# Reordering the feed-forward tail: adapter products, last row transposes and output products interleaved on the tensor, scalar and vector engines

A Trainium2 kernel in raw Bass, reviewed for correctness before it was run.

## The reference

~~~python
import numpy as np
import jax
import jax.numpy as jnp
def _softmax(x, axis=-1):
    return jax.nn.softmax(x, axis=axis)
def _gelu(x):
    return jax.nn.gelu(x, approximate=True)
def _silu(x):
    return jax.nn.silu(x)
def _sigmoid(x):
    return jax.nn.sigmoid(x)
def _layernorm(x, axis=-1, eps=1e-05):
    m = jnp.mean(x, axis=axis, keepdims=True)
    v = jnp.var(x, axis=axis, keepdims=True)
    return (x - m) / jnp.sqrt(v + eps)
def _scatter_add(tgt, idx, src, axis=0):
    return tgt.at[idx].add(src)
def _segment_sum(src, seg, n):
    return jax.ops.segment_sum(src, seg, n)
kernel_name = 'mk_decoder_preln_d1_seqx_r8_8c12b9'
def setup_inputs(seed: int=0):
    np.random.seed(seed)
    _w = jnp.asarray
    def _rec_inputs():
        import jax
        import jax.numpy as jnp
        _rk = jax.random.key(seed)
        x = 7.22e-05 + 1 * jax.random.normal(jax.random.fold_in(_rk, 1), (8, 128, 512), jnp.float32)
        _lenS = 128 - jax.random.randint(jax.random.fold_in(_rk, 7), (8,), 0, max(1, 128 // 4) + 1, jnp.int32)
        _lenS2 = 128 - jax.random.randint(jax.random.fold_in(_rk, 8), (8,), 0, max(1, 128 // 4) + 1, jnp.int32)
        _ctx_4096P = jax.random.normal(jax.random.fold_in(_rk, 11), (8, 16, 512), jnp.float32)
        _ctx_4096c = jax.random.dirichlet(jax.random.fold_in(_rk, 511), 0.3 * jnp.ones((16,), jnp.float32), (8, 128))
        _ctx_4096t = jnp.einsum('bsk,bkd->bsd', _ctx_4096c, _ctx_4096P)
        _ctx_4096t = _ctx_4096t * jax.lax.rsqrt(jnp.mean(jnp.square(_ctx_4096t)) + 1e-12) * 0.953939
        ctx_4096 = 4.13588e-05 + 0.999923 * (_ctx_4096t + 0.3 * jax.random.normal(jax.random.fold_in(_rk, 611), (8, 128, 512), jnp.float32))
        _validS = jnp.arange(128)[None, :] < _lenS[:, None]
        _validS2 = jnp.arange(128)[None, :] < _lenS2[:, None]
        _causal = jnp.tril(jnp.ones((128, 128), dtype=bool))
        mask_BxSxS2_bk0 = jnp.logical_not(jnp.broadcast_to(_validS2[:, None, :], (8, 128, 128)))
        return (x, ctx_4096, mask_BxSxS2_bk0)
    x, ctx_4096, mask_BxSxS2_bk0 = _rec_inputs()
    def _L0_attn_setup():
        import math
        import jax, jax.numpy as jnp
        import numpy as np
        B, T, E = (2, 256, 512)
        H, HKV = (32, 8)
        DH = E // H
        G = H // HKV
        ROPE_THETA = 500000.0
        ROPE_FACTOR = 32.0
        HI_FREQ_FACTOR = 4.0
        LO_FREQ_FACTOR = 1.0
        ORIG_CTX = 1024
        def _rope_cos_sin(t_len):
            inv_freq = 1.0 / ROPE_THETA ** (jnp.arange(0, DH, 2, dtype=jnp.float32) / DH)
            wavelen = 2.0 * math.pi / inv_freq
            cut_lo = ORIG_CTX / HI_FREQ_FACTOR
            cut_hi = ORIG_CTX / LO_FREQ_FACTOR
            inv_freq = jnp.where(wavelen > cut_hi, inv_freq / ROPE_FACTOR, inv_freq)
            smooth = (ORIG_CTX / wavelen - LO_FREQ_FACTOR) / (HI_FREQ_FACTOR - LO_FREQ_FACTOR)
            smoothed = (1.0 - smooth) * inv_freq / ROPE_FACTOR + smooth * inv_freq
            is_medium = ~(wavelen < cut_hi) & ~(wavelen > cut_lo)
            inv_freq = jnp.where(is_medium, smoothed, inv_freq)
            pos = jnp.arange(t_len, dtype=jnp.float32)
            freqs = pos[:, None] * inv_freq[None, :]
            emb = jnp.concatenate([freqs, freqs], axis=-1)
            return (jnp.cos(emb), jnp.sin(emb))
        def _rotate_half(x):
            x1, x2 = jnp.split(x, 2, axis=-1)
            return jnp.concatenate([-x2, x1], axis=-1)
        key = jax.random.key(seed)
        kx, kq, kk, kv, ko = jax.random.split(key, 5)
        w = lambda k, shape: jax.random.normal(k, shape, jnp.float32) * 0.02
        return {'x': jax.random.normal(kx, (B, T, E), jnp.float32), 'Wq': w(kq, (E, E)), 'Wk': w(kk, (HKV * DH, E)), 'Wv': w(kv, (HKV * DH, E)), 'Wo': w(ko, (E, E))}
    _L0_attn_all = _L0_attn_setup()
    _L0_attn_in = {k: v for k, v in _L0_attn_all.items() if k in ('Wq', 'Wk', 'Wv', 'Wo')}
    del _L0_attn_all
    def _L0_xattn_setup():
        import jax, jax.numpy as jnp
        import numpy as np
        B, LQ, LK, D, H, DH = (2, 128, 128, 512, 32, 128)
        EPS = 1e-05
        def _rmsnorm(x, weight):
            var = jnp.mean(jnp.square(x), axis=-1, keepdims=True)
            return x * jax.lax.rsqrt(var + EPS) * weight
        key = jax.random.key(seed)
        ks = jax.random.split(key, 8)
        scale = 0.02
        return {'hidden_states': jax.random.normal(ks[0], (B, LQ, D), jnp.float32), 'key_value_states': jax.random.normal(ks[1], (B, LK, D), jnp.float32), 'attention_mask': jax.random.randint(ks[2], (B, LQ, LK), 0, 2) > 0, 'position_bias': jax.random.normal(ks[3], (H, LQ, LK), jnp.float32), 'ln_weight': jnp.ones((D,), jnp.float32), 'w_q': jax.random.normal(ks[4], (H * DH, D), jnp.float32) * scale, 'w_k': jax.random.normal(ks[5], (H * DH, D), jnp.float32) * scale, 'w_v': jax.random.normal(ks[6], (H * DH, D), jnp.float32) * scale, 'w_out': jax.random.normal(ks[7], (D, H * DH), jnp.float32) * scale}
    _L0_xattn_all = _L0_xattn_setup()
    _L0_xattn_in = {k: v for k, v in _L0_xattn_all.items() if k in ('position_bias', 'ln_weight', 'w_q', 'w_k', 'w_v', 'w_out')}
    del _L0_xattn_all
    def _L0_ffn_setup():
        import jax, jax.numpy as jnp
        import numpy as np
        LORA_RANK = 16
        LORA_ALPHA = 16
        LORA_SCALE = LORA_ALPHA / LORA_RANK
        key = jax.random.key(seed)
        k1, k2, k3, k4, k5 = jax.random.split(key, 5)
        B, S, D_IN, D_OUT, N_LORA, R = (8, 256, 512, 512, 3, LORA_RANK)
        std = 1.0 / np.sqrt(D_IN)
        x = jax.random.normal(k1, (B, S, D_IN), dtype=jnp.float32)
        weight = jax.random.truncated_normal(k2, -3.0, 3.0, (D_OUT, D_IN), dtype=jnp.float32) * std
        bias = jax.random.normal(k3, (D_OUT,), dtype=jnp.float32) * 0.01
        lora_A = jax.random.normal(k4, (N_LORA, R, D_IN), dtype=jnp.float32) * std
        lora_B = jax.random.normal(k5, (N_LORA, D_OUT, R), dtype=jnp.float32) * 0.02
        lora_start_indices = jnp.arange(4, dtype=jnp.int64) * 2
        return {'x': x, 'weight': weight, 'bias': bias, 'lora_A': lora_A, 'lora_B': lora_B, 'lora_start_indices': lora_start_indices}
    _L0_ffn_all = _L0_ffn_setup()
    _L0_ffn_in = {k: v for k, v in _L0_ffn_all.items() if k in ('weight', 'bias', 'lora_A', 'lora_B', 'lora_start_indices')}
    del _L0_ffn_all
    return {'x': x, 'ctx_4096': ctx_4096, 'mask_BxSxS2_bk0': mask_BxSxS2_bk0, 'L0_attn_Wq': _L0_attn_in['Wq'], 'L0_attn_Wk': _L0_attn_in['Wk'], 'L0_attn_Wv': _L0_attn_in['Wv'], 'L0_attn_Wo': _L0_attn_in['Wo'], 'L0_xattn_position_bias': _L0_xattn_in['position_bias'], 'L0_xattn_ln_weight': _L0_xattn_in['ln_weight'], 'L0_xattn_w_q': _L0_xattn_in['w_q'], 'L0_xattn_w_k': _L0_xattn_in['w_k'], 'L0_xattn_w_v': _L0_xattn_in['w_v'], 'L0_xattn_w_out': _L0_xattn_in['w_out'], 'L0_ffn_weight': _L0_ffn_in['weight'], 'L0_ffn_bias': _L0_ffn_in['bias'], 'L0_ffn_lora_A': _L0_ffn_in['lora_A'], 'L0_ffn_lora_B': _L0_ffn_in['lora_B'], 'L0_ffn_lora_start_indices': _L0_ffn_in['lora_start_indices']}
def reference(x, ctx_4096, mask_BxSxS2_bk0, L0_attn_Wq, L0_attn_Wk, L0_attn_Wv, L0_attn_Wo, L0_xattn_position_bias, L0_xattn_ln_weight, L0_xattn_w_q, L0_xattn_w_k, L0_xattn_w_v, L0_xattn_w_out, L0_ffn_weight, L0_ffn_bias, L0_ffn_lora_A, L0_ffn_lora_B, L0_ffn_lora_start_indices):
    import jax
    import jax.numpy as jnp
    def _L0_attn_ref(x, Wq, Wk, Wv, Wo):
        import math
        import jax, jax.numpy as jnp
        import numpy as np
        B, T, E = (2, 256, 512)
        H, HKV = (32, 8)
        DH = E // H
        G = H // HKV
        ROPE_THETA = 500000.0
        ROPE_FACTOR = 32.0
        HI_FREQ_FACTOR = 4.0
        LO_FREQ_FACTOR = 1.0
        ORIG_CTX = 1024
        def _rope_cos_sin(t_len):
            inv_freq = 1.0 / ROPE_THETA ** (jnp.arange(0, DH, 2, dtype=jnp.float32) / DH)
            wavelen = 2.0 * math.pi / inv_freq
            cut_lo = ORIG_CTX / HI_FREQ_FACTOR
            cut_hi = ORIG_CTX / LO_FREQ_FACTOR
            inv_freq = jnp.where(wavelen > cut_hi, inv_freq / ROPE_FACTOR, inv_freq)
            smooth = (ORIG_CTX / wavelen - LO_FREQ_FACTOR) / (HI_FREQ_FACTOR - LO_FREQ_FACTOR)
            smoothed = (1.0 - smooth) * inv_freq / ROPE_FACTOR + smooth * inv_freq
            is_medium = ~(wavelen < cut_hi) & ~(wavelen > cut_lo)
            inv_freq = jnp.where(is_medium, smoothed, inv_freq)
            pos = jnp.arange(t_len, dtype=jnp.float32)
            freqs = pos[:, None] * inv_freq[None, :]
            emb = jnp.concatenate([freqs, freqs], axis=-1)
            return (jnp.cos(emb), jnp.sin(emb))
        def _rotate_half(x):
            x1, x2 = jnp.split(x, 2, axis=-1)
            return jnp.concatenate([-x2, x1], axis=-1)
        b, t, _ = x.shape
        q = (x @ Wq.T).reshape(b, t, H, DH).transpose(0, 2, 1, 3)
        k = (x @ Wk.T).reshape(b, t, HKV, DH).transpose(0, 2, 1, 3)
        v = (x @ Wv.T).reshape(b, t, HKV, DH).transpose(0, 2, 1, 3)
        cos, sin = _rope_cos_sin(t)
        cos = cos.astype(x.dtype)[None, None]
        sin = sin.astype(x.dtype)[None, None]
        q = q * cos + _rotate_half(q) * sin
        k = k * cos + _rotate_half(k) * sin
        qg = q.reshape(b, HKV, G, t, DH)
        scores = jnp.einsum('bhgtd,bhkd->bhgtk', qg.astype(jnp.float32), k.astype(jnp.float32)) / math.sqrt(DH)
        causal = jnp.tril(jnp.ones((t, t), dtype=bool))
        scores = jnp.where(causal[None, None, None], scores, jnp.finfo(jnp.float32).min)
        attn = jax.nn.softmax(scores, axis=-1).astype(x.dtype)
        ctx = jnp.einsum('bhgtk,bhkd->bhgtd', attn, v)
        out = ctx.reshape(b, H, t, DH).transpose(0, 2, 1, 3).reshape(b, t, E)
        return out @ Wo.T
    def _L0_xattn_ref(hidden_states, key_value_states, attention_mask, position_bias, ln_weight, w_q, w_k, w_v, w_out):
        import jax, jax.numpy as jnp
        import numpy as np
        B, LQ, LK, D, H, DH = (2, 128, 128, 512, 32, 128)
        EPS = 1e-05
        def _rmsnorm(x, weight):
            var = jnp.mean(jnp.square(x), axis=-1, keepdims=True)
            return x * jax.lax.rsqrt(var + EPS) * weight
        x = _rmsnorm(hidden_states, ln_weight)
        b, lq, _ = x.shape
        lk = key_value_states.shape[1]
        h_q = (x @ w_q.T).reshape(b, lq, H, DH)
        h_k = (key_value_states @ w_k.T).reshape(b, lk, H, DH)
        h_v = (key_value_states @ w_v.T).reshape(b, lk, H, DH)
        score = jnp.einsum('bqhd,bkhd->bhqk', h_q, h_k)
        score = score + position_bias[None]
        m = attention_mask[:, None]
        score = jnp.where(m, score, -jnp.inf)
        score = jax.nn.softmax(score, axis=-1)
        score = jnp.where(m, score, 0.0)
        attn = jnp.einsum('bhqk,bkhd->bqhd', score, h_v).reshape(b, lq, H * DH)
        out = attn @ w_out.T
        return hidden_states + out
    def _L0_ffn_ref(x, weight, bias, lora_A, lora_B, lora_start_indices):
        import jax, jax.numpy as jnp
        import numpy as np
        LORA_RANK = 16
        LORA_ALPHA = 16
        LORA_SCALE = LORA_ALPHA / LORA_RANK
        y = jnp.einsum('bsd,od->bso', x, weight) + bias
        B = x.shape[0]
        seg = jnp.searchsorted(lora_start_indices, jnp.arange(B), side='right') - 1
        adapter_idx = jnp.clip(seg - 1, 0, lora_A.shape[0] - 1)
        A = lora_A[adapter_idx]
        Bw = lora_B[adapter_idx]
        lo = jnp.einsum('bsr,bor->bso', jnp.einsum('bsd,brd->bsr', x, A), Bw) * LORA_SCALE
        use_lora = (seg > 0)[:, None, None]
        return y + jnp.where(use_lora, lo, jnp.zeros((), dtype=y.dtype))
    x = x + _L0_attn_ref(_layernorm(x, axis=-1), L0_attn_Wq, L0_attn_Wk, L0_attn_Wv, L0_attn_Wo)
    x = x + _L0_xattn_ref(_layernorm(x, axis=-1), ctx_4096, mask_BxSxS2_bk0, L0_xattn_position_bias, L0_xattn_ln_weight, L0_xattn_w_q, L0_xattn_w_k, L0_xattn_w_v, L0_xattn_w_out)
    x = x + _L0_ffn_ref(_layernorm(x, axis=-1), L0_ffn_weight, L0_ffn_bias, L0_ffn_lora_A, L0_ffn_lora_B, L0_ffn_lora_start_indices)
    return x
_drawn_inputs = setup_inputs
def setup_inputs(seed=0):
    import zlib
    import numpy as np
    out = dict(_drawn_inputs(seed))
    spreads = {'L0_xattn_ln_weight': (1.0, 0.2)}
    factors = {'L0_attn_Wq': 7.163, 'L0_attn_Wk': 6.342, 'L0_ffn_bias': 8.0}
    for name, (base, spread) in spreads.items():
        noise = np.random.default_rng([zlib.crc32(name.encode()), seed]).standard_normal(out[name].shape)
        drawn = base * np.exp(spread * noise) if base else spread * noise
        out[name] = jnp.asarray(drawn.astype(out[name].dtype))
    for name, factor in factors.items():
        out[name] = (out[name] * factor).astype(out[name].dtype)
    return out
~~~

## The kernel before

This version passed the check below.

Parts that the change does not touch are left out, as marked.

~~~python
from contextlib import ExitStack
import concourse.bass as bass
from concourse import mybir
F32 = mybir.dt.float32
F32R = mybir.dt.float32r
BF16 = mybir.dt.bfloat16
U8 = mybir.dt.uint8
I32 = mybir.dt.int32
ALU = mybir.AluOpType
ACT = mybir.ActivationFunctionType
AX = mybir.AxisListType
P = 128
NB = 8
D = 512
EC = D // P
EPS = 1e-5
MASKED = -1e30
SH, SKV, SD = 32, 8, 16
GR = SH // SKV
GROUPS = 8
SLOTS = GROUPS * NB
QP = 4
SSCALE = SD ** -0.5
XH_ = 32
PAIRS = XH_ // 2
STEPS = PAIRS * NB
HALF = NB // 2
LOOP = 2 * NB
HEAD = LOOP - HALF
ROUNDS = (STEPS - LOOP) // LOOP
TAIL = STEPS - HEAD - ROUNDS * LOOP
PART = 1024
RANK = 48
F_STAT = {STEPS - 4: (0, 1, 2), STEPS - 3: (3,), STEPS - 2: (4,), STEPS - 1: (5,)}
F_TURN = {STEPS - 4: (), STEPS - 3: (0, 1), STEPS - 2: (2, 3), STEPS - 1: (4,)}
PG_SQ, PG_SKVO, PG_CTX, PG_X0 = 0, 1, 2, 3
PG_FFN = PG_X0 + PAIRS
NPAGES = PG_FFN + 1
BESIDE = ("x0", "o", "x1", "k", "w", "q0", "q1", "v", "s0", "o", "s1", "q2", "w", "q3", "s2", "s3")
BESIDE_LAST = ("", "o", "n0", "n1", "w", "n2", "n3", "n4", "", "o", "n5", "", "w", "", "n6", "")
TAIL_PIECES = ("o", "w", "", "n")
FIRST = ("x0", "x1", "q0", "q1", "q2", "q3", "k", "v", "s0", "s1", "s2", "s3")
# ... lines 43 to 54 left out
C_TABQ, C_COSK, C_SINK, C_SEL, C_CAUSAL, C_IDENT = 0, 128, 256, 384, 384 + 1024, 384 + 1152
C_BATCH, C_ROWS = C_IDENT + 128, C_IDENT + 136
NCONST = C_IDENT + 137
def build(nc, x, pages, mask, posbias, lnw, ffn_bias, starts, consts, out):
    with ExitStack() as ctx:
        def sb(name, shape, dt=F32, scope=ctx):
            return scope.enter_context(nc.sbuf_tensor(name, shape, dt))
        def sem(name):
            return ctx.enter_context(nc.semaphore(name))
        bank = [ctx.enter_context(nc.psum_tensor(f"bank{i}", [P, 512], F32)) for i in range(8)]
        acc = sb("acc", [P, NB * D])
        XTH = sb("XTH", [P, EC * NB * P], F32R)
        XTL = sb("XTL", [P, EC * NB * P], F32R)
        CTH = sb("CTH", [P, EC * NB * P], F32R)
        CTL = sb("CTL", [P, EC * NB * P], F32R)
        raw = [sb(f"raw{i}", [P, PART]) for i in range(4)]
        WH = [sb(f"WH{i}", [P, 4 * PART], F32R) for i in range(2)]
        WL = [sb(f"WL{i}", [P, 4 * PART], F32R) for i in range(2)]
# ... lines 73 to 85 left out
        s_raw = [sem(f"raw_loaded{i}") for i in range(4)]
        raw_free = [sem(f"raw_split{i}") for i in range(4)]
        s_x = [sem(f"x_loaded{b}") for b in range(NB)]
        s_const, s_ident = sem("consts_loaded"), sem("ident_loaded")
# ... lines 90 to 112 left out
        f_n, f_x, f_hi, f_lo, f_a, f_am, f_ahi, f_alo, f_y, f_o = (sem(n) for n in (
            "f_norm", "f_transposed", "f_high", "f_low", "f_lora_mm", "f_lora_masked", "f_lora_high",
            "f_lora_low", "f_mm", "f_sum"))
        f_out = [sem(f"f_stored{i}") for i in range(2)]
        f_bias, co = sem("f_bias"), sem("coef")
        co_done, s_bias = sem("coef_done"), sem("bias_loaded")
        def at_least(eng, s, n):
            if isinstance(n, int) and n <= 0:
# ... lines 121 to 171 left out
        QH, QL = ([[sb(f"{n}{f}{h}", [P, D], F32R, ca) for h in range(2)] for f in range(2)]
                  for n in ("QH", "QL"))
        KHL = [[sb(f"KHL{f}{h}", [P, 2 * D], F32R, ca) for h in range(2)] for f in range(2)]
        VH, VL = ([[sb(f"{n}{f}{k}", [P, 2 * P], F32R, ca) for k in range(HALF)] for f in range(2)]
# ... lines 176 to 201 left out
        def _(sp):
            sp.dma_start(acc[:, 0:D], x[0]).then_inc(s_x[0], 16)
            sp.dma_start(acc[:, D:2 * D], x[1]).then_inc(s_x[1], 16)
            sp.dma_start(ident[:], consts[:, C_IDENT:C_IDENT + P]).then_inc(s_ident, 16)
            for g in range(NPAGES):
                for i in range(4):
                    at_least(sp, raw_free[i], g)
                    sp.dma_start(raw[i][:], pages[g, i]).then_inc(s_raw[i], 16)
                if g == 0:
# ... lines 211 to 225 left out
                if g > PG_X0 + 1 and g - PG_X0 < PAIRS:
                    p = g - PG_X0
                    sp.wait_ge(bm_done, NB * (p - 1))
                    sp.dma_start(pb[p % 2][:].rearrange("p (h k) -> p h k", h=2),
                                 posbias[2 * p:2 * p + 2].rearrange("h q k -> q h k")).then_inc(s_pb[p % 2], 16)
            sp.wait_ge(raw_free[2], NPAGES)
            sp.dma_start(bias_b, ffn_bias.partition_broadcast(P)).then_inc(s_bias, 16)
            for b in range(NB):
# ... lines 234 to 238 left out
        def _(pe):
# ... lines 240 to 346 left out
            for name in FIRST:
                if name == "q0":
                    for i in range(4):
                        pe.wait_ge(raw_free[i], PG_SQ + 1)
                if name == "k":
                    for i in range(4):
                        pe.wait_ge(raw_free[i], PG_SKVO + 1)
                    pe.wait_ge(s_const, 16)
                s_piece(name[0], (0, int(name[1:] or 0)))
# ... lines 356 to 366 left out
            def c_project_qk(n, q):
                k, f, slot = q % 4, (q // 4) % 2, (q // 8) % 2
                head, keys = k // 2, k % 2
                if q % 8 == 0:
                    pe.wait_ge(raw_free[0], PG_X0 + 1 + n // 8)
                if q % 8 == 1:
                    pe.wait_ge(raw_free[1], PG_X0 + 1 + n // 8)
                at_least(pe, qk_lo, n)
                XH, XL = (CTH, CTL) if keys else (XTH, XTL)
# ... lines 376 to 381 left out
            def c_project_v(n, q):
                b, slot = q % 8, (q // 8) % 2
                if q % 8 == 0:
                    pe.wait_ge(raw_free[2], PG_X0 + 1 + n // 8)
                at_least(pe, v_lo, n)
                for e in range(EC):
                    m = slice(e * NB * P + b * P, e * NB * P + (b + 1) * P)
                    w = slice(2 * PART + e * 2 * P, 2 * PART + (e + 1) * 2 * P)
                    i = split3(nc, bV[:, 0:2 * P], CTH[:, m], CTL[:, m], WH[slot][:, w], WL[slot][:, w],
                               e == 0, e == EC - 1)
                i.then_inc(v_mm, 1)
            def c_scores(t, q):
                f, k = (q // 4) % 2, q % 4
                if k == 0:
                    pe.wait_ge(qk_lo, t + HALF)
                at_least(pe, c_add, t)
                c = slice(k * P, (k + 1) * P)
                for h in range(2):
                    i = split3_wide(nc, bSC[:, h * 2 * P:(h + 1) * 2 * P], QH[f][h][:, c], QL[f][h][:, c],
                                    KHL[f][h][:, k * 2 * P:(k + 1) * 2 * P])
                i.then_inc(c_s, 1)
            def c_probs_t(t, q):
                pe.wait_ge(c_norm, t + 1)
                at_least(pe, c_tlo, t)
                for h in range(2):
                    i = nc.tensor.transpose(bT[:, h * P:(h + 1) * P], cP[q % 2][:, h * P:(h + 1) * P], ident[:])
                i.then_inc(c_t, 1)
            def c_values(t, q):
                f, k = (q // 4) % 2, q % 4
                pe.wait_ge(c_tlo, t + 1)
                pe.wait_ge(v_lo, t + 1)
                at_least(pe, c_olo, t)
                for h in range(2):
                    c, hl = slice(h * P, (h + 1) * P), slice(h * 2 * P, (h + 1) * 2 * P)
                    i = split3_wide(nc, bPV[:, hl], VH[f][k][:, c], VL[f][k][:, c], cT[:, hl])
                i.then_inc(c_pv, 1)
            def c_output(t, q):
                slot = (q // 8) % 2
                if q % 8 == 0:
                    pe.wait_ge(raw_free[3], PG_X0 + 1 + t // 8)
                pe.wait_ge(c_olo, t + 1)
                at_least(pe, c_acc, t)
                for h in range(2):
                    c, w = slice(h * P, (h + 1) * P), slice(3 * PART + h * D, 3 * PART + (h + 1) * D)
                    i = split3(nc, bOUT[:], oTH[:, c], oTL[:, c], WH[slot][:, w], WL[slot][:, w],
                               h == 0, h == 1)
                i.then_inc(c_out, 1)
            def c_step(t, q):
                c_scores(t, q)
                if not isinstance(t, int) or t >= 1:
                    c_probs_t(t - 1, (q - 1) % LOOP)
                ahead = not isinstance(t, int) or t + HALF < STEPS
                if ahead:
                    c_project_qk(t + HALF, (q + HALF) % LOOP)
                if not isinstance(t, int) or t >= 2:
                    c_output(t - 2, (q - 2) % LOOP)
                if not isinstance(t, int) or t >= 1:
                    c_values(t - 1, (q - 1) % LOOP)
                if ahead:
                    c_project_v(t + HALF, (q + HALF) % LOOP)
            def f_turn(b):
                pe.wait_ge(f_n, b + 1)
                at_least(pe, f_lo, b - 1)
                transposes(frow[b % 2], bank[6 + b % 2], f_x)
            for i in range(4):
                pe.wait_ge(raw_free[i], PG_CTX + 1)
            pe.wait_ge(b_lo, HALF)
            for n in range(HALF):
                c_project_qk(n, n)
                if TAIL_PIECES[n]:
                    s_piece(TAIL_PIECES[n], NB - 1)
                c_project_v(n, n)
            pe.wait_ge(b_lo, NB)
            for t in range(HEAD):
                c_step(t, t)
            with pe.Fori(0, ROUNDS) as r:
                for q in range(LOOP):
                    c_step(r * LOOP + (HEAD + q), (HEAD + q) % LOOP)
            for t in range(STEPS - TAIL, STEPS):
                c_step(t, t % LOOP)
                for b in F_TURN[t]:
                    f_turn(b)
            last = STEPS - 1
            c_probs_t(last, last % LOOP)
            c_output(last - 1, (last - 1) % LOOP)
            f_turn(5)
            c_values(last, last % LOOP)
            c_output(last, last % LOOP)
            f_turn(6)
            f_turn(7)
            for h in range(2):
                pe.wait_ge(f_lo, HALF * (h + 1))
                for e in range(EC):
                    m = slice(e * NB * P + h * HALF * P, e * NB * P + (h + 1) * HALF * P)
                    w = slice(2 * PART + e * RANK, 2 * PART + (e + 1) * RANK)
                    i = split3(nc, bank[h][0:RANK, :], fW[:, w], fL[:, w], XTH[:, m], XTL[:, m],
                               e == 0, e == EC - 1)
                i.then_inc(f_a, 1)
            for b in range(NB):
                y = bank[2 + b % 3]
                at_least(pe, f_o, b - 2)
                for e in range(EC):
                    m = slice(e * NB * P + b * P, e * NB * P + (b + 1) * P)
                    w = slice(e * D, (e + 1) * D)
                    split3(nc, y[:], XTH[:, m], XTL[:, m], fW[:, w], fL[:, w], e == 0, False)
                if b % HALF == 0:
                    pe.wait_ge(f_alo, b // HALF + 1)
                if b == 0:
                    pe.wait_ge(raw_free[3], NPAGES)
                c = slice(b * P, (b + 1) * P)
                split3(nc, y[:], laH[:, c], laL[:, c], lbH, lbL, False, True).then_inc(f_y, 1)
        @block.scalar
        def _(act):
            def copy(dst, src):
                return nc.scalar.activation(dst, src, ACT.Copy)
            def high(g):
                H, _ = page_slot(g)
                for i in range(4):
                    act.wait_ge(s_raw[i], 16 * (g + 1))
                    copy(part(H, i), raw[i][:]).then_inc(hi_done[i], 1)
            def high_piece(t, q):
                piece = page_piece(t, q)
                if not piece:
                    return
                g, i, slot = piece
                if i == 3:
                    act.wait_ge(c_out, t - 2)
                else:
                    act.wait_ge(qk_mm, t - i + 4)
                    act.wait_ge(v_mm, t - i + 4)
                act.wait_ge(s_raw[i], 16 * (g + 1))
                copy(part(WH[slot], i), raw[i][:]).then_inc(hi_done[i], 1)
            def rows_hi(dst, b, src):
                return copy(dst[:].rearrange("p (e t) -> p e t", e=EC)[:, :, b * P:(b + 1) * P],
                            src[:].rearrange("p (e t) -> p e t", e=EC))
            def s_exp(G):
                act.wait_ge(v_max, G + 1)
                for j in range(4):
                    head = GR * (4 * (G // 4 % 2) + j) + G % 4
                    c = sP[G % 4][:, j * P:(j + 1) * P]
                    i = nc.scalar.activation(c, c, ACT.Exp, bias=smax[G % 4][:, j:j + 1],
                                             accum_out=ssum[G // GROUPS % 2][:, head:head + 1])
                i.then_inc(a_exp, 1)
            def s_piece(kind, a):
                if kind == "x":
                    b = 2 * a[0] + a[1]
                    act.wait_ge(p_x, b + 1)
                    rows_hi(xTH, b, bPJ).then_inc(x_hi, 1)
                if kind == "n":
                    act.wait_ge(b_x, a + 1)
                    rows_hi(XTH, a, bPJ).then_inc(b_hi, 1)
                if kind == "o":
                    act.wait_ge(p_ot, a + 1)
                    copy(soTH, bPJ[:]).then_inc(ot_hi, 1)
                if kind == "v":
                    act.wait_ge(p_v, a[0] + 1)
                    copy(vS[a[0] % 2][:], bPJ[:, 0:2 * P]).then_inc(v_evac, 1)
                if kind == "s":
                    act.wait_ge(p_ks, QP * a[0] + a[1] + 1)
                    copy(kS[a[0] % 2][a[1]][:], bPJ[:]).then_inc(ks_ev, 1)
            for name in FIRST:
                if name == "q0":
                    high(PG_SQ)
                    high(PG_SKVO)
                s_piece(name[0], (0, int(name[1:] or 0)))
            s_exp(0)
            for G in range(SLOTS):
                if G + 1 < SLOTS:
                    s_exp(G + 1)
                if G == SLOTS - 2 * GROUPS:
                    act.wait_ge(p_v, NB // 2)
                    high(PG_CTX)
                if G == SLOTS - GROUPS:
                    high(PG_X0)
                if beside(G):
                    s_piece(*beside(G))
            def c_qk_hi(n, q):
                k, f = q % 4, (q // 4) % 2
                act.wait_ge(qk_mm, n + 1)
                if k % 2:
                    copy(halves(KHL[f][k // 2][:], 0), blocks(bQK[:])).then_inc(qk_hi, 1)
                else:
                    copy(QH[f][k // 2][:], bQK[:]).then_inc(qk_hi, 1)
            def c_v_hi(n, q):
                act.wait_ge(v_mm, n + 1)
                copy(VH[(q // 4) % 2][q % 4][:], bV[:, 0:2 * P]).then_inc(v_hi, 1)
            def c_t_hi(t, q):
                act.wait_ge(c_t, t + 1)
                at_least(act, c_pv, t)
                copy(halves(cT[:], 0), blocks(bT[:, 0:2 * P])).then_inc(c_thi, 1)
            def c_exps(t, q):
                act.wait_ge(c_max, t + 1)
                for h in range(2):
                    c = cP[q % 2][:, h * P:(h + 1) * P]
                    i = nc.scalar.activation(c, c, ACT.Exp, bias=cmax[q % 2][:, h:h + 1],
                                             accum_out=csum[q % 2][:, h:h + 1])
                i.then_inc(c_exp, 1)
            def c_o_hi(t, q):
                act.wait_ge(c_pv, t + 1)
                at_least(act, c_out, t)
                copy(blocks(oTH[:]), halves(bPV[:], 0)).then_inc(c_ohi, 1)
            def c_step(t, q):
                if not isinstance(t, int) or t >= 1:
                    c_t_hi(t - 1, (q - 1) % LOOP)
                c_exps(t, q)
                ahead = not isinstance(t, int) or t + HALF < STEPS
                if ahead:
                    c_qk_hi(t + HALF, (q + HALF) % LOOP)
                if not isinstance(t, int) or t >= 1:
                    c_o_hi(t - 1, (q - 1) % LOOP)
                if ahead:
                    c_v_hi(t + HALF, (q + HALF) % LOOP)
                high_piece(t, q)
            def f_hi_rows(b):
                act.wait_ge(f_x, b + 1)
                rows_hi(XTH, b, bank[6 + b % 2]).then_inc(f_hi, 1)
            for n in range(HALF):
                c_qk_hi(n, n)
                if TAIL_PIECES[n]:
                    s_piece(TAIL_PIECES[n], NB - 1)
                c_v_hi(n, n)
            act.wait_ge(xq, NB)
            act.wait_ge(w_acc, NB)
            high(PG_X0 + 1)
            for t in range(HEAD):
                c_step(t, t)
            with act.Fori(0, ROUNDS) as r:
                for q in range(LOOP):
                    c_step(r * LOOP + (HEAD + q), (HEAD + q) % LOOP)
            for t in range(STEPS - TAIL, STEPS):
                c_step(t, t % LOOP)
                for b in F_TURN[t]:
                    f_hi_rows(b)
            c_t_hi(STEPS - 1, (STEPS - 1) % LOOP)
            f_hi_rows(5)
            c_o_hi(STEPS - 1, (STEPS - 1) % LOOP)
            f_hi_rows(6)
            f_hi_rows(7)
            for h in range(2):
                act.wait_ge(f_am, h + 1)
                c = slice(h * D, (h + 1) * D)
                copy(laH[:, c], la[:, c]).then_inc(f_ahi, 1)
        @block.vector
        def _(dve):
            v = nc.vector
            def moments(k, b):
                m, ve = (mv, mv2, mv3)[k], (veps, veps2, veps3)[k]
                v.bn_stats(st6[:, 6 * b:6 * b + 6], acc[:, b * D:(b + 1) * D]).then_inc(st_done, 1)
                dve.wait_ge(st_done, NB * k + b + 1)
                v.bn_aggr(m[:, 2 * b:2 * b + 2], st6[:, 6 * b:6 * b + 6]).then_inc(mv_done, 1)
                dve.wait_ge(mv_done, NB * k + b + 1)
                v.tensor_scalar(ve[:, b:b + 1], m[:, 2 * b + 1:2 * b + 2], EPS, None, ALU.add)\
                 .then_inc(ve_done, 1)
            def normalise(dst, k, b):
                m, r = (mv, mv2, mv3)[k], (rstd, rstd2, rstd3)[k]
                dve.wait_ge(rstd_done, NB * k + b + 1)
                return v.tensor_scalar(dst, acc[:, b * D:(b + 1) * D], m[:, 2 * b:2 * b + 1], r[:, b:b + 1],
                                       ALU.subtract, ALU.mult)
            def rows_lo(L, H, b, src):
                c, h = (t.rearrange("p (e t) -> p e t", e=EC)[:, :, b * P:(b + 1) * P]
                        for t in (L[:], H[:].bitcast(F32)))
                return v.tensor_tensor(c, src[:].rearrange("p (e t) -> p e t", e=EC), h, ALU.subtract)
            def low(g, parts=range(4)):
                H, L = page_slot(g)
                for i in parts:
                    dve.wait_ge(hi_done[i], g + 1)
                    v.tensor_tensor(part(L, i), raw[i][:], part(H, i).bitcast(F32), ALU.subtract)\
                     .then_inc(raw_free[i], 1)
            def s_before(kind, a):
                if kind == "x":
                    b = 2 * a[0] + a[1]
                    at_least(dve, p_x, b)
                    normalise(row[0][:], 0, b).then_inc(xn_done, 1)
                if kind == "n":
                    if a == 0:
                        dve.wait_ge(p_x, NB)
                        dve.wait_ge(s_lnw, 16)
                    at_least(dve, b_x, a)
                    normalise(row[0][:], 1, a).then_inc(hid, 1)
                    dve.wait_ge(hid, a + 1)
                    c = acc[:, a * D:(a + 1) * D]
                    v.tensor_tensor(c, c, row[0][:], ALU.add).then_inc(hadd, 1)
                    dve.wait_ge(rms_ready, a + 1)
                    dve.wait_ge(hadd, a + 1)
                    v.scalar_tensor_tensor(out=row[0][:], in0=row[0][:], scalar=rms[:, a:a + 1],
                                           in1=lnw_b[:], op0=ALU.mult, op1=ALU.mult).then_inc(xq, 1)
            def s_piece(kind, a):
                if kind == "x":
                    b = 2 * a[0] + a[1]
                    dve.wait_ge(x_hi, b + 1)
                    rows_lo(xTL, xTH, b, bPJ).then_inc(x_lo, 1)
                if kind == "n":
                    dve.wait_ge(b_hi, a + 1)
                    rows_lo(XTL, XTH, a, bPJ).then_inc(b_lo, 1)
                if kind == "q":
                    dve.wait_ge(p_q, QP * a[0] + a[1] + 1)
                    v.tensor_tensor(qT[a[0] % 2][a[1]][:].rearrange("p (c t) -> p c t", c=4),
                                    bPJ[:].rearrange("p (c t) -> p c t", c=4), bcast(tabq, 4),
                                    ALU.mult).then_inc(q_rope, 1)
                if kind == "k":
                    dve.wait_ge(p_k, a[0] + 1)
                    at_least(dve, p_ks, QP * a[0])
                    for i, table in enumerate((cosk, sink)):
                        v.tensor_tensor(kr[i][:].rearrange("p (b t) -> p b t", b=2),
                                        bPJ[:, i * 2 * P:(i + 1) * 2 * P].rearrange("p (b t) -> p b t", b=2),
                                        bcast(table, 2), ALU.mult).then_inc(k_part, 1)
                    dve.wait_ge(k_part, 2 * a[0] + 2)
                    v.tensor_tensor(kr[0][:], kr[0][:], kr[1][:], ALU.add).then_inc(k_rope, 1)
                if kind == "o":
                    dve.wait_ge(ot_hi, a + 1)
                    v.tensor_tensor(soTL, bPJ[:], soTH.bitcast(F32), ALU.subtract).then_inc(ot_lo, 1)
                if kind == "w":
                    dve.wait_ge(p_w, a + 1)
                    c = acc[:, a * D:(a + 1) * D]
                    v.tensor_tensor(c, bW[:], c, ALU.add).then_inc(w_acc, 1)
                    dve.wait_ge(w_acc, a + 1)
                    moments(1, a)
            def s_mask_max(G):
                dve.wait_ge(p_s, G + 1)
                at_least(dve, p_t, G - 3)
                v.scalar_tensor_tensor(out=sP[G % 4][:].rearrange("p (c t) -> p c t", c=4),
                                       in0=bS[G % 4][:].rearrange("p (c t) -> p c t", c=4), scalar=SSCALE,
                                       in1=bcast(causal, 4), op0=ALU.mult, op1=ALU.add).then_inc(v_stt, 1)
                dve.wait_ge(v_stt, G + 1)
# ... lines 706 to 748 left out
            def c_qk_lo(n, q):
                k, f = q % 4, (q // 4) % 2
                dve.wait_ge(qk_hi, n + 1)
                if k % 2:
                    KK = KHL[f][k // 2][:]
# ... lines 754 to 789 left out
                b = q % NB
                dve.wait_ge(c_out, t + 1)
                at_least(dve, c_acc, t - NB + 1)
                a = acc[:, b * D:(b + 1) * D]
                v.tensor_tensor(a, bOUT[:], a, ALU.add).then_inc(c_acc, 1)
            def c_o_lo(t, q):
                dve.wait_ge(c_ohi, t + 1)
                v.tensor_tensor(blocks(oD[:]), halves(bPV[:], 0), blocks(oTH[:].bitcast(F32)), ALU.subtract)\
                 .then_inc(c_odiff, 1)
                dve.wait_ge(c_odiff, t + 1)
                v.tensor_tensor(blocks(oTL[:]), halves(bPV[:], 1), blocks(oD[:]), ALU.add).then_inc(c_olo, 1)
            def c_step(t, q):
                c_add_max(t, q)
                if not isinstance(t, int) or t >= 1:
                    c_t_lo(t - 1, (q - 1) % LOOP)
                c_normalise(t, q)
                ahead = not isinstance(t, int) or t + HALF < STEPS
                if ahead:
                    c_qk_lo(t + HALF, (q + HALF) % LOOP)
                if not isinstance(t, int) or t >= 2:
                    c_accumulate(t - 2, (q - 2) % LOOP)
                if not isinstance(t, int) or t >= 1:
                    c_o_lo(t - 1, (q - 1) % LOOP)
                if ahead:
                    c_v_lo(t + HALF, (q + HALF) % LOOP)
            def f_norm(b):
                dve.wait_ge(raw_free[b % 2], NPAGES)
                at_least(dve, f_x, b - 1)
                normalise(frow[b % 2], 2, b).then_inc(f_n, 1)
            def f_lo_rows(b):
                dve.wait_ge(f_hi, b + 1)
                rows_lo(XTL, XTH, b, bank[6 + b % 2]).then_inc(f_lo, 1)
            for n in range(HALF):
                if TAIL_PIECES[n] == "n":
                    s_before("n", NB - 1)
                c_qk_lo(n, n)
                if TAIL_PIECES[n]:
                    s_piece(TAIL_PIECES[n], NB - 1)
                c_v_lo(n, n)
            dve.wait_ge(s_small, 32)
            v.tensor_copy(st_f[:], st_i[:]).then_inc(co, 1)
            dve.wait_ge(co, 1)
            for i in range(4):
                v.tensor_scalar(cnt[:, i * NB:(i + 1) * NB], coefc[:, 0:NB], st_f[:, i:i + 1], None, ALU.is_ge)\
                 .then_inc(co, 1)
            dve.wait_ge(co, 5)
            v.tensor_reduce(cnt[:, 4 * NB:5 * NB], cnt[:, 0:4 * NB].rearrange("p (i b) -> p b i", i=4), AX.X,
                            ALU.add).then_inc(co, 1)
            dve.wait_ge(co, 6)
            v.tensor_scalar(coef[:], cnt[:, 4 * NB:5 * NB], coefc[:, NB:NB + 1], None, ALU.is_equal)\
             .then_inc(co_done, 1)
            dve.wait_ge(s_mask, 16)
            dve.wait_ge(hadd, NB)
            v.tensor_reduce(valid[:], mask8[:].rearrange("p (b k) -> p b k", b=NB), AX.X, ALU.max)\
             .then_inc(valid_done, 1)
            v.tensor_scalar(madd[:], mask8[:], 1.0, -MASKED, ALU.subtract, ALU.mult).then_inc(madd_done, 1)
            dve.wait_ge(valid_done, 1)
            for t in range(HEAD):
                c_step(t, t)
            with dve.Fori(0, ROUNDS) as r:
                for q in range(LOOP):
                    c_step(r * LOOP + (HEAD + q), (HEAD + q) % LOOP)
            for t in range(STEPS - TAIL, STEPS):
                for b in F_TURN[t]:
                    f_norm(b)
                c_step(t, t % LOOP)
                for b in F_STAT[t]:
                    dve.wait_ge(c_acc, STEPS - NB + b + 1)
                    moments(2, b)
                for b in F_TURN[t]:
                    f_lo_rows(b)
            last = STEPS - 1
            c_t_lo(last, last % LOOP)
            f_norm(5)
            c_accumulate(last - 1, (last - 1) % LOOP)
            dve.wait_ge(c_acc, STEPS - 1)
            moments(2, NB - 2)
            f_lo_rows(5)
            f_norm(NB - 2)
            c_o_lo(last, last % LOOP)
            f_lo_rows(NB - 2)
            c_accumulate(last, last % LOOP)
            dve.wait_ge(c_acc, STEPS)
            moments(2, NB - 1)
            f_norm(NB - 1)
            f_lo_rows(NB - 1)
            dve.wait_ge(raw_free[3], NPAGES)
            dve.wait_ge(co_done, 1)
            for h in range(2):
                dve.wait_ge(f_a, h + 1)
                for b in range(h * HALF, (h + 1) * HALF):
                    i = v.tensor_scalar(la[:, b * P:(b + 1) * P], bank[h][0:RANK, (b % HALF) * P:(b % HALF + 1) * P],
                                        coef[:, b:b + 1], None, ALU.mult)
                i.then_inc(f_am, 1)
                c = slice(h * D, (h + 1) * D)
                dve.wait_ge(f_ahi, h + 1)
                v.tensor_tensor(laL[:, c], la[:, c], laH[:, c].bitcast(F32), ALU.subtract).then_inc(f_alo, 1)
            for b in range(NB):
                dve.wait_ge(f_y, b + 1)
                dve.wait_ge(f_bias, b + 1)
                at_least(dve, f_out[b % 2], 16 * (b // 2))
                v.tensor_tensor(yo[b % 2], bank[2 + b % 3][:], acc[:, b * D:(b + 1) * D], ALU.add)\
                 .then_inc(f_o, 1)
        @block.gpsimd
        def _(pool):
            g_ = nc.gpsimd
            def low(g, i, slot=None):
                H, L = (WH[slot], WL[slot]) if slot is not None else page_slot(g)
                pool.wait_ge(hi_done[i], g + 1)
                g_.tensor_tensor(part(L, i), raw[i][:], part(H, i).bitcast(F32), ALU.subtract)\
                  .then_inc(raw_free[i], 1)
            def rsqrt(k, b):
                ve, r = (veps, veps2, veps3)[k], (rstd, rstd2, rstd3)[k]
                pool.wait_ge(ve_done, NB * k + b + 1)
                g_.tensor_tensor(r[:, b:b + 1], ve[:, b:b + 1], mhalf[:], ALU.pow).then_inc(rstd_done, 1)
            def rms_factor(b):
                r, m = rstd2[:, b:b + 1], rms[:, b:b + 1]
                pool.wait_ge(rstd_done, NB + b + 1)
                g_.tensor_tensor(m, r, r, ALU.mult).then_inc(ms_step, 1)
                pool.wait_ge(ms_step, 3 * b + 1)
                g_.tensor_tensor(m, m, mv2[:, 2 * b + 1:2 * b + 2], ALU.mult).then_inc(ms_step, 1)
                pool.wait_ge(ms_step, 3 * b + 2)
                g_.tensor_scalar(m, m, EPS, None, ALU.add).then_inc(ms_step, 1)
                pool.wait_ge(ms_step, 3 * b + 3)
                g_.tensor_tensor(m, m, mhalf[:], ALU.pow).then_inc(rms_ready, 1)
            g_.memset(mhalf[:], -0.5).then_inc(half_set, 1)
            pool.wait_ge(half_set, 1)
            for b in range(NB):
                rsqrt(0, b)
            for b in range(NB):
                if b == NB - 2:
                    for i in range(4):
                        low(PG_CTX, i)
                if b == NB - 1:
                    for i in range(4):
                        low(PG_X0, i)
                rsqrt(1, b)
                rms_factor(b)
            def bias_mask(t, q):
                p, b = (q // NB) % 2, q % NB
                if b == 0:
                    pool.wait_ge(s_pb[p], 16 * (t // LOOP + 1))
                at_least(pool, c_add, t - 1)
                g_.tensor_tensor(bm[q % 2].rearrange("p (h k) -> p h k", h=2),
                                 pb[p][:].rearrange("p (h k) -> p h k", h=2),
                                 bcast(madd[:, b * P:(b + 1) * P], 2), ALU.add).then_inc(bm_done, 1)
            def c_step(t, q):
                if not isinstance(t, int) or t + 1 < STEPS:
                    bias_mask(t + 1, (q + 1) % LOOP)
                piece = page_piece(t, q)
                if piece:
                    low(*piece)
            pool.wait_ge(madd_done, 1)
            pool.wait_ge(b_x, NB)
            pool.wait_ge(p_w, NB)
            bias_mask(0, 0)
            for i in range(4):
                low(PG_X0 + 1, i)
            for t in range(HEAD):
                c_step(t, t)
            with pool.Fori(0, ROUNDS) as r:
                for q in range(LOOP):
                    c_step(r * LOOP + (HEAD + q), (HEAD + q) % LOOP)
            for t in range(STEPS - TAIL, STEPS):
                c_step(t, t % LOOP)
                for b in F_STAT[t]:
                    rsqrt(2, b)
            rsqrt(2, NB - 2)
            rsqrt(2, NB - 1)
            pool.wait_ge(s_bias, 16)
            for b in range(NB):
                a = acc[:, b * D:(b + 1) * D]
                pool.wait_ge(f_n, b + 1)
                g_.tensor_tensor(a, a, bias_b, ALU.add).then_inc(f_bias, 1)
def rope_tables(n):
    import numpy as np
    f = np.float32
    inv = (f(1.0) / f(500000.0) ** (np.arange(0, SD, 2, dtype=f) / f(SD))).astype(f)
    wavelen = (f(2.0 * np.pi) / inv).astype(f)
    low, high = 1024 / 4.0, 1024 / 1.0
    scaled = np.where(wavelen > high, inv / f(32.0), inv).astype(f)
    smooth = ((f(1024) / wavelen - f(1.0)) / f(3.0)).astype(f)
    smoothed = ((f(1.0) - smooth) * scaled / f(32.0) + smooth * scaled).astype(f)
    medium = ~(wavelen < high) & ~(wavelen > low)
    scaled = np.where(medium, smoothed, scaled).astype(f)
    freqs = np.arange(n, dtype=f)[:, None] * scaled[None, :]
    emb = np.concatenate([freqs, freqs], axis=-1).astype(f)
    return np.cos(emb).astype(f), np.sin(emb).astype(f)
def shape_constants():
# ... lines 979 to 983 left out
    c[:, C_TABQ:C_TABQ + P] = np.tile(np.concatenate([cos.T, rot]), (4, 1))
    c[:, C_COSK:C_COSK + P] = np.tile(cos.T, (SKV, 1))
    c[:, C_SINK:C_SINK + P] = np.tile(rot, (SKV, 1))
# ... lines 987 to 994 left out
def weight_pages(ctx, Wq, Wk, Wv, Wo, w_q, w_k, w_v, w_out, ffn, lora_a, lora_b):
    import numpy as np
    def on_partitions(wT):
        return wT.reshape(EC, P, -1).transpose(1, 0, 2)
    pages = np.zeros((NPAGES, 4, P, PART), np.float32)
    swapped = (np.arange(SD) + SD // 2) % SD
    rows = np.concatenate([h * SD + np.concatenate([np.arange(SD), swapped]) for h in range(SH)])
# ... lines 1002 to 1017 left out
def kernel(**inputs):
# ... lines 1019 to 1037 left out
    args = [nc.dram_tensor(k, v.shape, mybir.dt.from_np(v.dtype), kind="ExternalInput").ap()
            for k, v in arrays.items()]
    out = nc.dram_tensor("out", (NB, P, D), F32, kind="ExternalOutput").ap()
# ... lines 1041 to 1044 left out
~~~

## The change

The feed-forward phase used to finish all eight row transposes before it started the two low-rank adapter products and the eight output products. This version starts the adapter product of batches 0–3 right after the last cross-attention output product, since those rows are already split. It then places the transpose of batch 6 before the first output product and that of batch 7 between the first two. The scalar and vector streams are reordered to match, so that the tensor engine has work while the last rows are normalised, transposed and split.

~~~diff
--- before.py
+++ after.py
@@ -466,19 +466,18 @@
             c_output(last - 1, (last - 1) % LOOP)
             f_turn(5)
             c_values(last, last % LOOP)
             c_output(last, last % LOOP)
-            f_turn(6)
-            f_turn(7)
-            for h in range(2):
+            def f_adapter(h):
                 pe.wait_ge(f_lo, HALF * (h + 1))
+                pe.wait_ge(raw_free[2], NPAGES)
                 for e in range(EC):
                     m = slice(e * NB * P + h * HALF * P, e * NB * P + (h + 1) * HALF * P)
                     w = slice(2 * PART + e * RANK, 2 * PART + (e + 1) * RANK)
                     i = split3(nc, bank[h][0:RANK, :], fW[:, w], fL[:, w], XTH[:, m], XTL[:, m],
                                e == 0, e == EC - 1)
                 i.then_inc(f_a, 1)
-            for b in range(NB):
+            def f_product(b):
                 y = bank[2 + b % 3]
                 at_least(pe, f_o, b - 2)
                 for e in range(EC):
                     m = slice(e * NB * P + b * P, e * NB * P + (b + 1) * P)
@@ -489,8 +488,16 @@
                 if b == 0:
                     pe.wait_ge(raw_free[3], NPAGES)
                 c = slice(b * P, (b + 1) * P)
                 split3(nc, y[:], laH[:, c], laL[:, c], lbH, lbL, False, True).then_inc(f_y, 1)
+            f_adapter(0)
+            f_turn(6)
+            f_product(0)
+            f_turn(7)
+            f_product(1)
+            f_adapter(1)
+            for b in range(2, NB):
+                f_product(b)
         @block.scalar
         def _(act):
             def copy(dst, src):
                 return nc.scalar.activation(dst, src, ACT.Copy)
@@ -614,11 +621,10 @@
                     f_hi_rows(b)
             c_t_hi(STEPS - 1, (STEPS - 1) % LOOP)
             f_hi_rows(5)
             c_o_hi(STEPS - 1, (STEPS - 1) % LOOP)
-            f_hi_rows(6)
-            f_hi_rows(7)
             for h in range(2):
+                f_hi_rows(6 + h)
                 act.wait_ge(f_am, h + 1)
                 c = slice(h * D, (h + 1) * D)
                 copy(laH[:, c], la[:, c]).then_inc(f_ahi, 1)
         @block.vector
@@ -870,27 +876,32 @@
             f_lo_rows(NB - 2)
             c_accumulate(last, last % LOOP)
             dve.wait_ge(c_acc, STEPS)
             moments(2, NB - 1)
-            f_norm(NB - 1)
-            f_lo_rows(NB - 1)
-            dve.wait_ge(raw_free[3], NPAGES)
-            dve.wait_ge(co_done, 1)
-            for h in range(2):
+            def f_adapter(h):
                 dve.wait_ge(f_a, h + 1)
                 for b in range(h * HALF, (h + 1) * HALF):
                     i = v.tensor_scalar(la[:, b * P:(b + 1) * P], bank[h][0:RANK, (b % HALF) * P:(b % HALF + 1) * P],
                                         coef[:, b:b + 1], None, ALU.mult)
                 i.then_inc(f_am, 1)
                 c = slice(h * D, (h + 1) * D)
                 dve.wait_ge(f_ahi, h + 1)
                 v.tensor_tensor(laL[:, c], la[:, c], laH[:, c].bitcast(F32), ALU.subtract).then_inc(f_alo, 1)
-            for b in range(NB):
+            def f_sum(b):
                 dve.wait_ge(f_y, b + 1)
                 dve.wait_ge(f_bias, b + 1)
                 at_least(dve, f_out[b % 2], 16 * (b // 2))
                 v.tensor_tensor(yo[b % 2], bank[2 + b % 3][:], acc[:, b * D:(b + 1) * D], ALU.add)\
                  .then_inc(f_o, 1)
+            dve.wait_ge(raw_free[3], NPAGES)
+            dve.wait_ge(co_done, 1)
+            f_norm(NB - 1)
+            f_adapter(0)
+            f_lo_rows(NB - 1)
+            f_sum(0)
+            f_adapter(1)
+            for b in range(1, NB):
+                f_sum(b)
         @block.gpsimd
         def _(pool):
             g_ = nc.gpsimd
             def low(g, i, slot=None):
~~~

## The check

The check is the build for the chip, then a run in the instruction-level simulator with its race detector on. The run must end, and the outputs must be finite and agree with the reference within bounds. The ways it can end:

A. it passes
B. a data race: two accesses to the same memory (SBUF, PSUM or DRAM) that nothing orders, a PSUM bank conflict among them
C. a semaphore race: a wait that different increments can meet, or an increment or clear that is not ordered with a wait and can change what the wait sees
D. deadlock or hang: instructions wait on each other for ever, whether the build finds the cycle, the simulator stops, or the run times out
E. NaN or inf turns up in an output or on the way
F. wrong values: finite, but they differ from the reference by more than the check allows
G. a read of memory that was never written or still holds another tile's data, or an access out of bounds
H. the build refuses the kernel: no space, an operand or instruction that the hardware rules do not allow, or a check of the builder such as low-precision accumulation
I. the chip stops the program with an error

## The review, before the run

Order on each engine after the change:
- PE: `c_output(last)`, `f_adapter(0)`, `f_turn(6)`, `f_product(0)`, `f_turn(7)`, `f_product(1)`, `f_adapter(1)`, products 2–7.
- ACT: rows 6, `laH` half 0, rows 7, `laH` half 1.
- DVE: rows 6 low, `c_accumulate(last)`, moments 7, norm 7, adapter 0, rows 7 low, sum 0, adapter 1, sums 1–7.

**Deadlock.**
- `f_adapter(0)` needs `f_lo` ≥ 4. Rows 0–3 are split by step STEPS-2, so this is met.
- `f_turn(6)` needs `f_n` ≥ 7 and `f_lo` ≥ 5. Norm 6 stands before `c_o_lo(last)`, which `c_output(last)` has already waited for.
- `f_product(0)` waits for `f_alo` ≥ 1. That needs DVE adapter 0, which needs `f_a` 1 (already issued) and `f_ahi` 1. ACT reaches that copy after rows 6, whose `f_x` 7 precedes the product on PE.
- Norm 7 needs `f_x` ≥ 6 and pool's `rsqrt(2, 7)`. Pool issues that before its bias loop, so no cycle arises.
- `f_turn(7)` follows product 0. Then come ACT rows 7, DVE rows 7, and `f_lo` 8 for `f_adapter(1)`.
- DVE sum 0 needs `f_y` 1 and `f_bias` 1. Adapter 1 needs `f_a` 2, and PE needs no `f_o` before it.
- Product 3 needs `f_o` 1 and product 4 needs `f_o` 2 and `f_alo` 2. All are reachable.
- Final counts: `f_x`, `f_hi`, `f_lo`, `f_n`, `f_y`, `f_o` reach 8; `f_a`, `f_am`, `f_ahi`, `f_alo` reach 2. Each has one incrementing engine.

**XTH/XTL.** Products 0–1 read batches 0 and 1 while ACT and DVE write batches 6 and 7. The columns `e*NB*P + b*P` are disjoint. The old code let `f_adapter(0)` overlap the row-7 writes. Products 4–7 follow the `f_lo` ≥ 8 wait in `f_adapter(1)`.

**Weights.** Part 2 gets the explicit `pe.wait_ge(raw_free[2], NPAGES)`. Parts 0 and 1 are covered because `f_norm` waits `raw_free[b % 2]` and PE waits `f_n`. Part 3 keeps its wait in product 0.

**la, laH, laL, frow, yo.**
- The `raw_free[3]` wait suggests `la` lies in `raw[3]`. It still precedes the first write of `la`.
- `laH` half 0 is written after `f_am` 1, hence after PE's `c_output(last)` and DVE's `c_accumulate(last)`. Reuse of cross-attention space would be ordered.
- Norm 7 overwrites `frow[1]` only after `f_x` ≥ 6.
- Sum 0 writes `yo[0]` after rows 7 low, so every transpose of `frow` has finished. If `yo[0]` shared the first half of `la`, that half is already consumed by adapter 0.
- `acc`: pool adds the bias only after `f_n` ≥ b+1, and the sum waits `f_bias`.

**PSUM.** Banks 6 and 7: `f_turn(6)` waits `f_lo` ≥ 5 and `f_turn(7)` waits ≥ 6, so the earlier reader of each bank is done. Banks 2–4: `f_o` ≥ b-2 fits a rotation of three. Cross-attention uses the other six banks, and their last readers must be done before reuse:
- `bQK`: `qk_lo` reached STEPS through `c_scores`.
- `bV`: `v_lo`, `bT`: `c_tlo`, `bPV`: `c_olo`, all waited by PE.
- `bSC`: covered through `c_norm`.
- `bOUT`: read by `c_accumulate(last)`. PE no longer waits for it before `f_adapter(0)` or the first matmuls of `f_product(0)`. Previously `f_turn(7)` gave that order through `f_n` ≥ 8.

**Least trust.** The `bOUT` gap matters only if `bOUT` is bank 0 or bank 2. Banks 3, 4 and 1 are first rewritten after `f_alo` 1, hence after that accumulate; bank 5 is never rewritten. The assignment is in the omitted lines. With `f_turn` on banks 6 and 7 during cross-attention, the six names fill banks 0–5. Pipeline order would put `bOUT` at 5, the bank the FFN skips. This is an inference, so a race keeps some weight.

**Numerics.** Operands, accumulation flags and split terms are unchanged. Each product group opens with its own first matmul in its own bank.

A 76%, B 15%, C 1%, D 3%, E 1%, F 2%, G 1%, H 1%, I 0%.

Forecast: A.

## The result

The version passed the check.

## Which parts matter

Each of these was run through the same check:

- the change without its part at lines 887 to 893 (from `for b in range(NB):`) of the kernel before: deadlocked ("DeadlockException: Deadlock detected! / simulate(): machine quiescent with 9 timeline(s) still parked — deadlock: /   core 0 I-258: parked on SemWait { wait: SyncWait { sync_type: semaphore, id: 202, ant_name: Some("f_sum"), wait_mode: sem_ge_imm, wait_value: Some(1), wait_reg: None }, receive_overhead_ns: 0 }")

## Why

The change holds because the three streams were reordered in agreement. Each wait is fed by something that stands earlier on its own engine, or by another engine whose path to it is free.

**The adapter handshake.** On PE, `f_product(0)` contains `pe.wait_ge(f_alo, b // HALF + 1)`, and `f_turn(7)` stands after it. On ACT, the new loop puts `f_hi_rows(6 + h)` before each `laH` copy, so the half-0 copy stands before rows 7. On DVE, `f_adapter(0)` stands before `f_lo_rows(NB - 1)`, which waits `f_hi` ≥ 8. So `f_a` 1, `f_am` 1, `f_ahi` 1 and `f_alo` 1 all arrive without the transpose of row 7.

Two slips would break this; neither was run.
- With `f_hi_rows(7)` before the first `laH` copy, ACT waits `f_x` 8 from `f_turn(7)`. PE is stopped earlier at `f_alo` 1, and DVE's adapter waits `f_ahi` 1, which stands later on ACT.
- With `f_lo_rows(NB - 1)` before `f_adapter(0)`, DVE waits `f_hi` 8. ACT would give that only after `f_am` 1, which stands later on DVE.

**The run with a part left out.** Without the part at lines 887 to 893, the check reported a deadlock. As the diff reads, `f_adapter` is then defined on DVE but never called. The calls to `f_norm(NB - 1)` and `f_lo_rows(NB - 1)` are gone as well.
- After `moments(2, NB - 1)`, DVE comes straight to the sum loop and waits `f_y` ≥ 1.
- On PE, the `f_alo` wait in `f_product(0)` stands before the increment of `f_y`.
- `f_alo` is incremented only in the body that is not called. DVE therefore waits for PE, and PE for an increment that never comes.

The printed wait is on `f_sum` ≥ 1. That is the name of `f_o`, which the same DVE loop would have raised next. Which engine owns I-258 is not shown. This run shows that the calls, left out together, are needed. It does not test each one alone, nor other orders of them.

**The early weight read.** `f_adapter(0)` now starts before `f_turn(7)`, so it no longer inherits that turn's `f_n` ≥ 8 wait. `pe.wait_ge(raw_free[2], NPAGES)` orders it directly after the split of its weight part. Without that line PE would still have waited `f_n` ≥ 6 in `f_turn(5)`, which needs `rsqrt(2, 5)`, and that stands on the pool engine after the page splits in its steps. That variant was not run.

**Operands.** `f_adapter(0)` and products 0 and 1 read batches 0–3, and rows 6 and 7 are written to disjoint columns. `pe.wait_ge(f_lo, HALF * (h + 1))` with h = 1 requires all eight rows before half 1. Products 4–7 stand after it.

**PSUM.** `bank[2 + b % 3]` comes round again after three products, and `at_least(pe, f_o, b - 2)` makes product 3 wait for sum 0. Banks 6 and 7 are guarded by `at_least(pe, f_lo, b - 1)`.

The weak place is `bOUT`. Its last reader is `c_accumulate(last)`, and nothing printed makes PE wait for it before writing banks 0 and 2. The pass with the race detector on agrees with `bOUT` lying elsewhere, but the assignment is in omitted lines.

**Not settled.** The evidence does not show where `la`, `laH`, `frow` and `yo` lie. It also does not show whether the new order is faster.

## On a chip

No run on a chip is shown. The Trainium skill's "PSUM — Partial Sum Buffer" page says that two engines in one bank and quadrant at once raise an error and can corrupt data, so the tail depends on `bOUT` really lying outside banks 0 and 2. The printed code does not show that, and the gain in time is unmeasured as well.

## The review in hindsight

The forecast was right. The deciding step was the walk through all three streams with the adapter handshake in the middle: "`f_product(0)` waits for `f_alo` ≥ 1. That needs DVE adapter 0, which needs `f_a` 1 (already issued) and `f_ahi` 1. ACT reaches that copy after rows 6". This is the chain that the run with a part left out broke, and it ended in a deadlock.

The review also found an order that the change removed and that no printed line restores for banks 0 and 2. PE used to start the adapter and output products only after `f_n` ≥ 8, and so after `c_accumulate(last)`. The review narrowed the exposure to banks 0 and 2 by showing that banks 3, 4 and 1 are first rewritten after `f_alo` 1. It marked the placing of `bOUT` as an inference and kept 15% for a race, which suits what the printed lines can show.

One small gap is that it noted the new `raw_free[2]` wait without tracing what else orders the read. The earlier start drops the `f_n` ≥ 8 wait that used to stand before the read, while `f_n` ≥ 6 from `f_turn(5)` remains.

## What to carry to other kernels

When work is moved across several in-order engine streams, list each engine's new order and follow every handshake round the engines. Calls missing from one stream left the machine parked in the run above. For each wait that the moved code used to stand behind, name what it ordered besides its own data, such as weight splits and the last readers of PSUM banks, and find the line that orders it now. A deadlock report may name a semaphore far from the cause, so trace back to the increment that is never issued.
